# A change to a kernel

A Trainium2 kernel in raw Bass. Each change is traced through the code before it is run; then its result is given, and at the end why.

## The inputs

From the reference program:

~~~python
kernel_name = 'mk_sandwich_d1_jaxref_r8_15763e'
_drawn_inputs = setup_inputs
def setup_inputs(seed: int=0):
    np.random.seed(seed)
    _w = jnp.asarray
    def _L0_attn_setup():
        import jax, jax.numpy as jnp
        import numpy as np
        import math
        B, S, D = (4, 256, 128)
        H = 16
        HD = D // H
        DL = 32
        LAMBDA_DECAY = 0.01
        key = jax.random.key(seed)
        ks = jax.random.split(key, 8)
        sc = lambda fan_in: 1.0 / math.sqrt(fan_in)
        return {'x': jax.random.normal(ks[0], (B, S, D), dtype=jnp.float32), 'W_q': jax.random.normal(ks[1], (D, D), dtype=jnp.float32) * sc(D), 'W_k': jax.random.normal(ks[2], (D, D), dtype=jnp.float32) * sc(D), 'W_v': jax.random.normal(ks[3], (D, D), dtype=jnp.float32) * sc(D), 'W_o': jax.random.normal(ks[4], (D, D), dtype=jnp.float32) * sc(D), 'W_down_kv': jax.random.normal(ks[5], (D, DL), dtype=jnp.float32) * sc(D), 'W_up_k': jax.random.normal(ks[6], (DL, D), dtype=jnp.float32) * sc(DL), 'W_up_v': jax.random.normal(ks[7], (DL, D), dtype=jnp.float32) * sc(DL)}
    _L0_attn_in = _L0_attn_setup()
    def _L0_ffn_setup():
        import jax, jax.numpy as jnp
        import numpy as np
        DIM = 128
        HIDDEN = 384
        SCALE = 1.0 / 127.0
        def _dequant(w_int, dtype):
            return w_int.astype(dtype) * jnp.asarray(SCALE, dtype)
        key = jax.random.key(seed)
        k_x, k_g, k_u, k_d = jax.random.split(key, 4)
        x = jax.random.normal(k_x, (4, 256, DIM), dtype=jnp.float32)
        w_gate = jax.random.randint(k_g, (HIDDEN, DIM), -127, 128, dtype=jnp.int32)
        w_up = jax.random.randint(k_u, (HIDDEN, DIM), -127, 128, dtype=jnp.int32)
        w_down = jax.random.randint(k_d, (DIM, HIDDEN), -127, 128, dtype=jnp.int32)
        return {'x': x, 'w_gate': w_gate, 'w_up': w_up, 'w_down': w_down}
    _L0_ffn_in = _L0_ffn_setup()
    _d = {'L0_attn_x': _L0_attn_in['x'], 'L0_attn_W_q': _L0_attn_in['W_q'], 'L0_attn_W_k': _L0_attn_in['W_k'], 'L0_attn_W_v': _L0_attn_in['W_v'], 'L0_attn_W_o': _L0_attn_in['W_o'], 'L0_attn_W_down_kv': _L0_attn_in['W_down_kv'], 'L0_attn_W_up_k': _L0_attn_in['W_up_k'], 'L0_attn_W_up_v': _L0_attn_in['W_up_v'], 'L0_ffn_w_gate': _L0_ffn_in['w_gate'], 'L0_ffn_w_up': _L0_ffn_in['w_up'], 'L0_ffn_w_down': _L0_ffn_in['w_down']}
    _x0 = _d['L0_attn_x']
    _d['L0_attn_x'] = jax.random.normal(jax.random.fold_in(jax.random.key(seed), 1), (8, 512, 128), dtype=_x0.dtype)
    del _x0
    return _d
def setup_inputs(seed=0):
    import zlib
    import numpy as np
    out = dict(_drawn_inputs(seed))
    spreads = {}
    factors = {}
    for name, (base, spread) in spreads.items():
        noise = np.random.default_rng([zlib.crc32(name.encode()), seed]).standard_normal(out[name].shape)
        drawn = base * np.exp(spread * noise) if base else spread * noise
        out[name] = jnp.asarray(drawn.astype(out[name].dtype))
    for name, factor in factors.items():
        out[name] = (out[name] * factor).astype(out[name].dtype)
    return out
~~~

## The kernel

This version passes the check below.

~~~python
from contextlib import ExitStack
import concourse.bass as bass
from concourse import mybir
F32 = mybir.dt.float32
BF16 = mybir.dt.bfloat16
I32 = mybir.dt.int32
ALU = mybir.AluOpType
ACT = mybir.ActivationFunctionType
B, S, D = 8, 512, 128
H, HD, DL = 16, 8, 32
HID = 384
P = 128
T = S // P
J = HID // P
HG = 4
NG = H // HG
SLOTS = 2 * T * NG
GS = SLOTS // NG
DECAY = 0.01
SCORE_SCALE = 1.0 / float(D) ** 0.5
DEQUANT = 1.0 / 127.0
EPS = 1e-5
Q_PART = (0, 0, 0, 1, 1, 2)
K_PART = (0, 1, 2, 0, 1, 0)
ROWS = HD * len(Q_PART)
MAX_ROW = 2 * ROWS
ALL_ROWS = MAX_ROW + 3
QA, QB, KA, KB = range(4)
PRE = {1: ("xT", 0), 2: ("q", 0), 5: ("k", 0), 7: ("v", 0), 30: ("maxT", 0)}
ATT = {6: ("maxT", 1), 14: ("maxT", 2), 22: ("maxT", 3), 11: ("oT", 0), 19: ("oT", 1), 27: ("oT", 2)}
POST = {3: ("oT", 3), 4: ("aT", 0), 8: ("y", 0), 10: ("x1T", 0), 12: ("gate", 0), 13: ("up", 0),
        15: ("gate", 1), 16: ("up", 1), 17: ("gate", 2), 18: ("up", 2), 21: ("down", 0)}
MAX_TILES = (3, 3, 3, 3, 2, 2, 0, 0)
def started(n):
    return max(n, 0) if isinstance(n, int) else n
def runs(p):
    if not isinstance(p, int):
        return True, True, True
    return p + 1 < B, 0 <= p < B, p >= 1
def jobs(p):
    pre, att, post = runs(p)
    return {**(PRE if pre else {}), **(ATT if att else {}), **(POST if post else {})}
def job_number(p, slot):
    def whole(n):
        return min(n, B) if isinstance(n, int) else n
    before = len(PRE) * whole(p + 1) + len(ATT) * started(p) + len(POST) * started(p - 1)
    return before + sum(s <= slot for s in jobs(p))
def max_group(p, slot):
    return p * NG + slot // GS + 1
def has_max(p, slot):
    pre, att, _ = runs(p)
    return pre if slot // GS == NG - 1 else att
def wait(eng, sem, n):
    if isinstance(n, int) and n <= 0:
        return
    eng.wait_ge(sem, n)
def sandwich(nc, x, w_q, w_k, w_v, w_o, w_dkv, w_uk, w_uv, w_gate, w_up, w_down, out):
    with ExitStack() as ctx:
        def sb(name, shape, dt=F32):
            return ctx.enter_context(nc.sbuf_tensor(name, shape, dt))
        def psum(name, shape):
            return ctx.enter_context(nc.psum_tensor(name, shape, F32))
        def sem(name):
            return ctx.enter_context(nc.semaphore(name))
        spill = nc.dram_tensor("qk_parts", (P, 3, 4, S), BF16, kind="Internal").ap()
        score = psum("score", [P, 2, 2, S])
        rowscore = psum("rowscore", [P, 2, S])
        o_acc = psum("o_acc", [P, S])
        work = psum("work", [P, S])
        q_op = [sb(f"q_op{i}", [P, H, S], BF16) for i in range(2)]
        ka_op = [sb(f"ka_op{i}", [P, H, S], BF16) for i in range(2)]
        kb_op = [sb(f"kb_op{i}", [P, H, S], BF16) for i in range(2)]
        v_op = [sb(f"v_op{i}", [P, T, H, 32]) for i in range(2)]
        probs = sb("probs", [P, 4, 2, S])
        forms = sb("forms", [P, 4, S])
        parts = sb("parts", [P, 3, 4, S], BF16)
        qk = sb("qk", [P, 2, S])
        x_in = sb("x_in", [P, T, D])
        x_res = sb("x_res", [P, T, D])
        xn = sb("xn", [P, T, D])
        xn_t = sb("xn_t", [P, S])
        o_sb = sb("o_sb", [P, S])
        attn = sb("attn", [P, T, D])
        yn = sb("yn", [P, T, D])
        x1 = sb("x1", [P, T, D])
        x1n, x1n_t = attn, xn_t
        th = sb("th", [P, S])
        attn_t = th
        hid = sb("hid", [P, J, S])
        row_max = sb("row_max", [P, HG * T])
        max_junk = sb("max_junk", [P, 2, S], BF16)
        neg_max = sb("neg_max", [HG * T, 3, P], BF16)
        max_rest = sb("max_rest", [HG * T, P])
        den = sb("den", [P, T, HG])
        stats = [sb(f"stats{i}", [P, T, 6]) for i in range(4)]
        moments = [sb(f"moments{i}", [P, T, 2]) for i in range(4)]
        rstd = [sb(f"rstd{i}", [P, T]) for i in range(4)]
        ident = sb("ident", [P, P])
        minus_half = sb("minus_half", [P, T])
        grow = sb("grow", [P, 3, S])
        fix_row = sb("fix_row", [P, S + (T - 1) * P])
        fix_key = sb("fix_key", [P, P])
        wq_sb = sb("wq_sb", [P, D])
        wo_sb = sb("wo_sb", [P, D])
        wkv = sb("wkv", [P, 2, D])
        wd_sb = sb("wd_sb", [P, DL])
        wup = sb("wup", [DL, 2, D])
        wkv_sum_t = sb("wkv_sum_t", [P, D])
        lat_t = sb("lat_t", [DL, D])
        wkv_full = sb("wkv_full", [P, 2, D])
        w_int = xn[:, 0:J, :].bitcast(I32), x1n[:, 0:J, :].bitcast(I32), yn[:, 0:J, :].bitcast(I32)
        w_raw = forms[:, 0:3, 0:HID]
        wffn = sb("wffn", [P, 3, J, P])
        x_tiles = x.rearrange("b (t p) d -> b p t d", p=P)
        out_tiles = out.rearrange("b (t p) d -> b p t d", p=P)
        x_loaded, xres_loaded, stored = sem("x_loaded"), sem("xres_loaded"), sem("stored")
        w_loaded, spilled, operands_in, max_in = sem("w_loaded"), sem("spilled"), sem("operands_in"), sem("max_in")
        const_ready, exp_ready, grow_ready = sem("const_ready"), sem("exp_ready"), sem("grow_ready")
        dequantised, sum_ready = sem("dequantised"), sem("sum_ready")
        fold_done, fold_copied = sem("fold_done"), sem("fold_copied")
        turned, turned_copied = sem("turned"), sem("turned_copied")
        op_ones, v_zeroed, v_set = sem("op_ones"), sem("v_zeroed"), sem("v_set")
        job_done, job_read = sem("job_done"), sem("job_read")
        form_ready, part1_ready, rest1_ready = sem("form_ready"), sem("part1_ready"), sem("rest1_ready")
        part2_ready, part3_ready = sem("part2_ready"), sem("part3_ready")
        rstd_ready = [sem(f"rstd_ready_{n}") for n in ("x", "y", "x1", "f")]
        ln_step = [sem(f"ln_step_{n}") for n in ("x", "y", "x1", "f")]
        x1_ready = sem("x1_ready")
        tanh_ready, out_ready = sem("tanh_ready"), sem("out_ready")
        rowscore_ready, rowscore_used = sem("rowscore_ready"), sem("rowscore_used")
        neg1_ready, rest_ready, neg2_ready, neg3_ready = sem("neg1_ready"), sem("rest_ready"), sem("neg2_ready"), sem("neg3_ready")
        score_ready, fixed, shifted = sem("score_ready"), sem("fixed"), sem("shifted")
        exp_done, pv_done, o_copied = sem("exp_done"), sem("pv_done"), sem("o_copied")
        den_ready = sem("den_ready")
        passed = {e: sem(f"passed_{e}") for e in ("sp", "dve", "pool")}
        def wait_alone(eng, name, awaited, n):
            if isinstance(n, int):
                wait(eng, awaited, n)
            else:
                eng.wait_ge(awaited, n).then_inc(passed[name], 1)
        DMAS_IN = 4 * len(Q_PART)
        block = ctx.enter_context(nc.Block())
        def over_phases(phase):
            def engine(eng):
                phase(eng, -1, 1)
                phase(eng, 0, 0)
                with eng.Fori(0, (B - 2) // 2) as i:
                    phase(eng, i * 2 + 1, 1)
                    phase(eng, i * 2 + 2, 0)
                phase(eng, B - 1, 1)
                phase(eng, B, 0)
            return engine
        def batch_of(dram, b):
            return dram[bass.ds(b, 1)].rearrange("a p t d -> p (a t) d")
        def sync_phase(sp, p, par):
            pre, att, post = runs(p)
            j = p + 1
            nxt = 1 - par
            if post:
                wait_alone(sp, "sp", x1_ready, p - 1)
                sp.dma_start(x_res[:], batch_of(x_tiles, p - 1)).then_inc(xres_loaded, 16)
            if pre:
                wait_alone(sp, "sp", ln_step[0], 4 * j)
                sp.dma_start(x_in[:], batch_of(x_tiles, j)).then_inc(x_loaded, 16)
                wait_alone(sp, "sp", operands_in, 16 * DMAS_IN * j)
                for half in range(2):
                    wait_alone(sp, "sp", part3_ready, 2 * j + half + 1)
                    sp.dma_start(spill[:, :, 2 * half:2 * half + 2, :],
                                 parts[:, :, 2 * half:2 * half + 2, :]).then_inc(spilled, 16)
                    if half == 0:
                        wait_alone(sp, "sp", shifted, SLOTS * (j - 1))
                        wait_alone(sp, "sp", op_ones, 2)
                    wait_alone(sp, "sp", spilled, 16 * (2 * j + half + 1))
                    for s in range(len(Q_PART)):
                        for form in (QA, QB) if half == 0 else (KA, KB):
                            op = (q_op, q_op, ka_op, kb_op)[form][nxt]
                            row = HD * s + (ROWS if form in (QB, KB) else 0)
                            part = (Q_PART if half == 0 else K_PART)[s]
                            sp.dma_start(op[row:row + HD],
                                         spill[:, part, form, :].rearrange("(h d) t -> d h t", d=HD)
                                         ).then_inc(operands_in, 16)
            if post:
                wait_alone(sp, "sp", out_ready, p)
                sp.dma_start(batch_of(out_tiles, p - 1), x1[:]).then_inc(stored, 16)
        @block.sync
        def _(sp):
            for dst, src in ((wkv[:, 0, :], w_k), (wkv[:, 1, :], w_v), (wd_sb[:], w_dkv), (wup[:, 0, :], w_uk),
                             (wup[:, 1, :], w_uv), (wq_sb[:], w_q), (wo_sb[:], w_o),
                             (w_int[0], w_gate.rearrange("(j p) d -> p j d", p=P)),
                             (w_int[1], w_up.rearrange("(j p) d -> p j d", p=P)),
                             (w_int[2], w_down.rearrange("d (j p) -> d j p", p=P))):
                sp.dma_start(dst, src).then_inc(w_loaded, 16)
            over_phases(sync_phase)(sp)
            sp.wait_ge(stored, 16 * B)
            sp.wait_ge(spilled, 16 * 2 * B)
        def pe_phase(pe, p, par):
            pre, att, post = runs(p)
            j, nxt = p + 1, 1 - par
            todo = jobs(p)
            def scores(n):
                g, kt, pair = n // GS, n % GS // 2, n % 2
                if n == 0:
                    pe.wait_ge(operands_in, 16 * DMAS_IN * (p + 1))
                if n % GS == 0:
                    pe.wait_ge(max_in, 16 * 3 * (p * NG + g + 1))
                wait(pe, exp_done, SLOTS * p + n - 1)
                for i in range(2):
                    h = g * HG + 2 * pair + i
                    keys = slice(P * kt, P * kt + P)
                    bank = score[:, n % 2, i, :]
                    if kt < T - 1:
                        pe.matmul(bank[:, P * kt + P:S], ka_op[par][0:ALL_ROWS, h, keys],
                                  q_op[par][0:ALL_ROWS, h, P * kt + P:S], start=True, stop=True, skip_group_check=True)
                    if kt > 0:
                        pe.matmul(bank[:, 0:P * kt], kb_op[par][0:ALL_ROWS, h, keys],
                                  q_op[par][0:ALL_ROWS, h, 0:P * kt], start=True, stop=True, skip_group_check=True)
                    mm = pe.matmul(bank[:, keys], ka_op[par][0:MAX_ROW, h, keys], q_op[par][0:MAX_ROW, h, keys],
                                   start=True, stop=False, skip_group_check=True)
                mm.then_inc(score_ready, 1)
            def shift(n):
                g, kt, pair = n // GS, n % GS // 2, n % 2
                pe.wait_ge(fixed, SLOTS * p + n + 1)
                keys = slice(P * kt, P * kt + P)
                for i in range(2):
                    h = g * HG + 2 * pair + i
                    mm = pe.matmul(score[:, n % 2, i, keys], ka_op[par][MAX_ROW:ALL_ROWS, h, keys],
                                   q_op[par][MAX_ROW:ALL_ROWS, h, keys], start=False, stop=True, skip_group_check=True)
                mm.then_inc(shifted, 1)
            def row_scores(n):
                if not has_max(p, n):
                    return
                i0 = sum(MAX_TILES[:n % GS])
                mg = max_group(p, n)
                own = n // GS < NG - 1
                side, g = (par, n // GS + 1) if own else (nxt, 0)
                for i in range(i0, i0 + MAX_TILES[n % GS]):
                    if i == 0 and not own:
                        pe.wait_ge(operands_in, 16 * DMAS_IN * (j + 1))
                    wait(pe, rowscore_used, mg * HG * T + i - 1)
                    h, qt = g * HG + i // T, i % T
                    pe.matmul(rowscore[:, i % 2, :], q_op[side][0:MAX_ROW, h, P * qt:P * qt + P],
                              ka_op[side][0:MAX_ROW, h, :], start=True, stop=True).then_inc(rowscore_ready, 1)
            def weighted(n):
                g, kt = n // GS, n % GS // 2
                pe.wait_ge(exp_done, SLOTS * p + n + 2)
                if kt == 0:
                    wait(pe, o_copied, NG * p + g)
                for i in range(HG):
                    mm = pe.matmul(o_acc[32 * i:32 * i + 32, :], v_op[par][:, kt, g * HG + i, :],
                                   probs[:, (n + i // 2) % 4, i % 2, :], start=kt == 0, stop=kt == T - 1)
                mm.then_inc(pv_done, 1)
            def weighted_last():
                if not post:
                    return
                pe.wait_ge(exp_done, SLOTS * p)
                for i in range(HG):
                    mm = pe.matmul(o_acc[32 * i:32 * i + 32, :], v_op[nxt][:, T - 1, H - HG + i, :],
                                   probs[:, (SLOTS - 2 + i // 2) % 4, i % 2, :], start=False, stop=True)
                mm.then_inc(pv_done, 1)
            def turn(src):
                for t in range(T):
                    mm = pe.transpose(work[:, P * t:P * t + P], src(t), ident[:])
                return mm
            def job(kind, i, n):
                wait(pe, job_read, job_number(p, n) - 1)
                if kind == "xT":
                    pe.wait_ge(ln_step[0], 4 * (j + 1))
                    mm = turn(lambda t: xn[:, t, :])
                elif kind in "qk":
                    w = wq_sb[:] if kind == "q" else wkv_full[:, 0, :]
                    mm = pe.matmul(work[:], w, xn_t[:], start=True, stop=True)
                elif kind == "v":
                    for t in range(T):
                        mm = pe.matmul(work[:, P * t:P * t + P], xn_t[:, P * t:P * t + P], wkv_full[:, 1, :],
                                       start=True, stop=True)
                elif kind == "maxT":
                    pe.wait_ge(rowscore_used, HG * T * (max_group(p, n) + 1))
                    mm = pe.transpose(work[0:HG * T, 0:P], row_max[:], ident[:])
                elif kind == "oT":
                    pe.wait_ge(o_copied, NG * (p - 1 if i == 3 else p) + i + 1)
                    mm = turn(lambda t: o_sb[:, P * t:P * t + P])
                elif kind == "aT":
                    mm = turn(lambda t: attn[:, t, :])
                elif kind == "y":
                    for t in range(T):
                        mm = pe.matmul(work[:, P * t:P * t + P], attn_t[:, P * t:P * t + P], wo_sb[:],
                                       start=True, stop=True)
                elif kind == "x1T":
                    pe.wait_ge(ln_step[2], 4 * p)
                    mm = turn(lambda t: x1n[:, t, :])
                elif kind in ("gate", "up"):
                    mm = pe.matmul(work[:], wffn[:, 0 if kind == "gate" else 1, i, :], x1n_t[:], start=True, stop=True)
                else:
                    for t in range(T):
                        for k in range(J):
                            mm = pe.matmul(work[:, P * t:P * t + P], hid[:, k, P * t:P * t + P], wffn[:, 2, k, :],
                                           start=k == 0, stop=k == J - 1)
                mm.then_inc(job_done, 1)
            for n in range(SLOTS):
                if att:
                    scores(n)
                row_scores(n)
                if n in todo:
                    job(*todo[n], n)
                if att:
                    shift(n)
                if n == 0:
                    weighted_last()
                elif att and n % 2 == 0:
                    weighted(n - 2)
        @block.tensor
        def _(pe):
            pe.wait_ge(const_ready, 1)
            pe.wait_ge(sum_ready, 1)
            pe.transpose(score[:, 0, 0, 0:D], wkv[:, 0, :], ident[:]).then_inc(fold_done, 1)
            pe.wait_ge(fold_copied, 1)
            pe.matmul(score[0:DL, 0, 1, 0:D], wd_sb[:], wkv_sum_t[:], start=True, stop=True).then_inc(fold_done, 1)
            pe.wait_ge(fold_copied, 2)
            for i in range(2):
                mm = pe.matmul(score[:, 0, 0, D * i:D * i + D], lat_t[:], wup[:, i, :], start=True, stop=True)
            mm.then_inc(fold_done, 1)
            for m in range(3):
                pe.wait_ge(dequantised, m + 1)
                for k in range(J):
                    mm = pe.transpose(score[:, 1, m % 2, P * k:P * k + P] if m < 2 else o_acc[:, P * k:P * k + P],
                                      w_raw[:, m, P * k:P * k + P], ident[:])
                mm.then_inc(turned, 1)
            pe.wait_ge(fold_copied, 3)
            pe.wait_ge(turned_copied, 3)
            over_phases(pe_phase)(pe)
        def act_phase(act, p, par):
            pre, att, post = runs(p)
            j, nxt = p + 1, 1 - par
            todo = jobs(p)
            def first_part(half):
                f = slice(2 * half, 2 * half + 2)
                act.wait_ge(form_ready, 2 * j + half + 1)
                wait(act, spilled, 32 * j)
                nc.scalar.copy(parts[:, 0, f, :], forms[:, f, :]).then_inc(part1_ready, 1)
            def second_part(half):
                f = slice(2 * half, 2 * half + 2)
                act.wait_ge(rest1_ready, 2 * j + half + 1)
                nc.scalar.copy(parts[:, 1, f, :], forms[:, f, :]).then_inc(part2_ready, 1)
            for n in range(SLOTS):
                if att:
                    act.wait_ge(shifted, SLOTS * p + n + 1)
                    wait(act, pv_done, SLOTS // 2 * p + n // 2 - 1)
                    nc.scalar.activation(probs[:, n % 4], score[:, n % 2], ACT.Exp,
                                         scale=SCORE_SCALE).then_inc(exp_done, 1)
                if (post and n == 0) or (att and n and n % GS == 0):
                    act.wait_ge(pv_done, SLOTS // 2 * p + n // 2)
                    wait(act, job_done, job_number(p, n - 5) if n else job_number(p, 0))
                    nc.scalar.copy(o_sb[:], o_acc[:]).then_inc(o_copied, 1)
                if n % GS == GS - 1 and has_max(p, n):
                    own = n // GS < NG - 1
                    op, g = (q_op[par], n // GS + 1) if own else (q_op[nxt], 0)
                    act.wait_ge(neg3_ready, max_group(p, n) + 1)
                    for c in range(3):
                        act.dma_start(op[MAX_ROW + c:MAX_ROW + c + 1, g * HG:(g + 1) * HG, :]
                                      .rearrange("p h (q t) -> p (h q) t", q=T), neg_max[:, c, :]).then_inc(max_in, 16)
                if pre:
                    if n == 5:
                        first_part(0)
                    elif n == 7:
                        second_part(0)
                    elif n == 9:
                        first_part(1)
                    elif n == 12:
                        second_part(1)
                if n not in todo:
                    continue
                kind, i = todo[n]
                if kind in ("xT", "q", "k", "v", "aT", "x1T", "gate"):
                    act.wait_ge(job_done, job_number(p, n))
                if kind == "xT":
                    nc.scalar.copy(xn_t[:], work[:]).then_inc(job_read, 1)
                elif kind in ("q", "k"):
                    nc.scalar.copy(qk[:, 0 if kind == "q" else 1, :], work[:]).then_inc(job_read, 1)
                elif kind == "v":
                    wait(act, pv_done, SLOTS // 2 * (j - 1))
                    act.wait_ge(v_set, 2)
                    nc.scalar.copy(v_op[nxt][:, :, :, 0:HD],
                                   work[:].rearrange("p (t h d) -> p t h d", t=T, h=H)).then_inc(job_read, 1)
                elif kind == "aT":
                    nc.scalar.copy(attn_t[:], work[:]).then_inc(job_read, 1)
                elif kind == "x1T":
                    nc.scalar.copy(x1n_t[:], work[:]).then_inc(job_read, 1)
                elif kind == "gate":
                    nc.scalar.activation(th[:], work[:], ACT.Tanh, scale=0.5).then_inc(tanh_ready, 1)
        @block.scalar
        def _(act):
            act.wait_ge(exp_ready, 3)
            nc.scalar.activation(grow[:, 0, :], grow[:, 0, :], ACT.Exp, scale=-DECAY)
            nc.scalar.activation(grow[:, 2, :], grow[:, 2, :], ACT.Exp, scale=-DECAY)
            nc.scalar.activation(grow[:, 1, :], grow[:, 1, :], ACT.Exp, scale=DECAY)
            nc.scalar.activation(fix_row[:], fix_row[:], ACT.Exp, scale=2 * DECAY)
            nc.scalar.activation(fix_key[:], fix_key[:], ACT.Exp, scale=2 * DECAY).then_inc(grow_ready, 1)
            act.wait_ge(fold_done, 1)
            nc.scalar.copy(wkv_sum_t[:], score[:, 0, 0, 0:D]).then_inc(fold_copied, 1)
            act.wait_ge(fold_done, 2)
            nc.scalar.copy(lat_t[:], score[0:DL, 0, 1, 0:D]).then_inc(fold_copied, 1)
            act.wait_ge(fold_done, 3)
            nc.scalar.copy(wkv_full[:], score[:, 0, 0, 0:2 * D].rearrange("p (i d) -> p i d", i=2)).then_inc(fold_copied, 1)
            for m in range(3):
                act.wait_ge(turned, m + 1)
                src = score[:, 1, m, 0:HID] if m < 2 else o_acc[:, 0:HID]
                nc.scalar.copy(wffn[:, m], src.rearrange("p (j q) -> p j q", j=J)).then_inc(turned_copied, 1)
            over_phases(act_phase)(act)
        def dve_phase(dve, p, par):
            pre, att, post = runs(p)
            j = p + 1
            todo = jobs(p)
            def layer_norm(src, dst, which, b, done):
                step, st, mo, rs = ln_step[which], stats[which], moments[which], rstd[which]
                per = 4 if done is step else 3
                for t in range(T):
                    ins = nc.vector.bn_stats(st[:, t, :], src(t))
                ins.then_inc(step, 1)
                wait_alone(dve, "dve", step, per * b + 1)
                for t in range(T):
                    ins = nc.vector.bn_aggr(mo[:, t, :], st[:, t, :])
                ins.then_inc(step, 1)
                dve.wait_ge(step, per * b + 2)
                nc.vector.tensor_scalar(rs[:], mo[:, :, 1], EPS, None, ALU.add).then_inc(step, 1)
                dve.wait_ge(rstd_ready[which], b + 1)
                for t in range(T):
                    ins = nc.vector.tensor_scalar(dst[:, t, :], src(t), mo[:, t, 0:1], rs[:, t:t + 1],
                                                  ALU.subtract, ALU.mult)
                ins.then_inc(done, 1)
            def fix(n):
                kt = n % GS // 2
                dve.wait_ge(score_ready, SLOTS * p + n + 1)
                block_ = score[:, n % 2, :, P * kt:P * kt + P]
                nc.vector.tensor_tensor(block_, block_, fix_key[:, None, :].broadcast_to([P, 2, P]),
                                        ALU.mult).then_inc(fixed, 1)
            def maxima(n):
                if not has_max(p, n):
                    return
                i0, mg = sum(MAX_TILES[:n % GS]), max_group(p, n)
                for i in range(i0, i0 + MAX_TILES[n % GS]):
                    wait_alone(dve, "dve", rowscore_ready, mg * HG * T + i + 1)
                    nc.vector.tensor_tensor_reduce(out=max_junk[:, i % 2, :], in0=rowscore[:, i % 2, :], in1=fix_row[:, P * (T - 1 - i % T):P * (T - 1 - i % T) + S],
                                                   scale=1.0, scalar=-3.0e38, op0=ALU.mult, op1=ALU.max,
                                                   accum_out=row_max[:, i:i + 1]).then_inc(rowscore_used, 1)
            def heads_out(g, done_groups):
                sums = work[:].rearrange("p (t i c) -> p t i c", t=T, i=HG)
                nc.vector.reciprocal(den[:], sums[:, :, :, HD]).then_inc(den_ready, 1)
                dve.wait_ge(den_ready, done_groups + 1)
                dst = attn[:, :, g * HG * HD:(g + 1) * HG * HD].rearrange("p t (i d) -> p t i d", i=HG)
                nc.vector.tensor_tensor(dst, sums[:, :, :, 0:HD], den[:, :, :, None].broadcast_to([P, T, HG, HD]),
                                        ALU.mult).then_inc(job_read, 1)
            def tile(buf):
                return lambda t: buf[:, P * t:P * t + P]
            for n in range(SLOTS):
                if att:
                    fix(n)
                maxima(n)
                if pre and n == 0:
                    dve.wait_ge(x_loaded, 16 * (j + 1))
                    wait(dve, job_done, job_number(p, 0))
                    layer_norm(lambda t: x_in[:, t, :], xn, 0, j, ln_step[0])
                if post and n == 9:
                    dve.wait_ge(x1_ready, p)
                    layer_norm(lambda t: x1[:, t, :], x1n, 2, p - 1, ln_step[2])
                if n not in todo:
                    continue
                kind, i = todo[n]
                number = job_number(p, n)
                if kind in ("maxT", "oT", "y", "up", "down"):
                    dve.wait_ge(job_done, number)
                if kind == "maxT":
                    mg = max_group(p, n)
                    raw = work[0:HG * T, 0:P]
                    wait(dve, max_in, 48 * mg)
                    nc.vector.tensor_scalar(neg_max[:, 0, :], raw, -1.0, None, ALU.mult).then_inc(neg1_ready, 1)
                    dve.wait_ge(neg1_ready, mg + 1)
                    nc.vector.scalar_tensor_tensor(out=max_rest[:], in0=raw, scalar=-1.0, in1=neg_max[:, 0, :],
                                                   op0=ALU.mult, op1=ALU.subtract).then_inc(job_read, 1)
                elif kind == "oT":
                    heads_out(i, NG * (p - 1 if i == 3 else p) + i)
                elif kind == "y":
                    layer_norm(tile(work), yn, 1, p - 1, job_read)
                elif kind == "gate":
                    dve.wait_ge(tanh_ready, J * (p - 1) + i + 1)
                    nc.vector.scalar_tensor_tensor(out=th[:], in0=th[:], scalar=1.0, in1=work[:],
                                                   op0=ALU.add, op1=ALU.mult).then_inc(job_read, 1)
                elif kind == "up":
                    dve.wait_ge(job_read, number - 1)
                    nc.vector.tensor_tensor(hid[:, i, :], th[:], work[:], ALU.mult).then_inc(job_read, 1)
                elif kind == "down":
                    layer_norm(tile(work), yn, 3, p - 1, job_read)
        @block.vector
        def _(dve):
            dve.wait_ge(w_loaded, 16 * 10)
            nc.vector.tensor_tensor(wkv[:, 0, :], wkv[:, 0, :], wkv[:, 1, :], ALU.add).then_inc(sum_ready, 1)
            for m in range(3):
                nc.vector.tensor_scalar(w_raw[:, m, :].rearrange("p (j d) -> p j d", j=J), w_int[m], DEQUANT,
                                        0.5 if m == 2 else 1.0, ALU.mult, ALU.mult).then_inc(dequantised, 1)
            dve.wait_ge(const_ready, 3)
            nc.vector.tensor_scalar(fix_row[:], fix_row[:], 0.0, None, ALU.min).then_inc(exp_ready, 1)
            nc.vector.tensor_scalar(fix_key[:], fix_key[:], 0.0, None, ALU.min).then_inc(exp_ready, 1)
            for i in range(2):
                nc.vector.memset(ka_op[i][0:MAX_ROW].rearrange("p h t -> p (h t)").bitcast(F32), 0.0)
                nc.vector.memset(kb_op[i][0:MAX_ROW].rearrange("p h t -> p (h t)").bitcast(F32), 0.0)
                nc.vector.memset(ka_op[i][MAX_ROW:ALL_ROWS], 1.0)
                nc.vector.memset(kb_op[i][MAX_ROW:ALL_ROWS], 1.0).then_inc(op_ones, 1)
            dve.wait_ge(grow_ready, 1)
            over_phases(dve_phase)(dve)
        def pool_phase(pool, p, par):
            pre, att, post = runs(p)
            j = p + 1
            def form(half):
                f = slice(2 * half, 2 * half + 2)
                pool.wait_ge(job_read, job_number(p, 5 if half else 2))
                wait(pool, part3_ready, 2 * j)
                nc.gpsimd.tensor_tensor(forms[:, f, :], qk[:, half:half + 1, :].broadcast_to([P, 2, S]),
                                        grow[:, half and 1 or 0:(half and 1 or 0) + 2, :],
                                        ALU.mult).then_inc(form_ready, 1)
            def rest(half):
                f = slice(2 * half, 2 * half + 2)
                pool.wait_ge(part1_ready, 2 * j + half + 1)
                nc.gpsimd.tensor_tensor(forms[:, f, :], forms[:, f, :], parts[:, 0, f, :],
                                        ALU.subtract).then_inc(rest1_ready, 1)
            def third_part(half):
                f = slice(2 * half, 2 * half + 2)
                pool.wait_ge(part2_ready, 2 * j + half + 1)
                nc.gpsimd.tensor_tensor(parts[:, 2, f, :], forms[:, f, :], parts[:, 1, f, :],
                                        ALU.subtract).then_inc(part3_ready, 1)
            def inverse_root(which, b):
                pool.wait_ge(ln_step[which], (4 if which in (0, 2) else 3) * b + 3)
                nc.gpsimd.tensor_tensor(rstd[which][:], rstd[which][:], minus_half[:], ALU.pow).then_inc(rstd_ready[which], 1)
            for n in range(SLOTS):
                if pre and n == 0:
                    inverse_root(0, j)
                if pre and n == 3:
                    form(0)
                if pre and n == 5:
                    rest(0)
                if n % GS == 6 and has_max(p, n):
                    mg = max_group(p, n)
                    wait_alone(pool, "pool", job_read, job_number(p, n))
                    nc.gpsimd.tensor_copy(neg_max[:, 1, :], max_rest[:]).then_inc(neg2_ready, 1)
                    pool.wait_ge(neg2_ready, mg + 1)
                    nc.gpsimd.tensor_tensor(neg_max[:, 2, :], max_rest[:], neg_max[:, 1, :],
                                            ALU.subtract).then_inc(neg3_ready, 1)
                if pre and n == 6:
                    form(1)
                if post and n == 8:
                    inverse_root(1, p - 1)
                    pool.wait_ge(xres_loaded, 16 * p)
                    pool.wait_ge(job_read, job_number(p, 8))
                    wait(pool, stored, 16 * (p - 1))
                    nc.gpsimd.tensor_tensor(x1[:], yn[:], x_res[:], ALU.add).then_inc(x1_ready, 1)
                if post and n == 9:
                    inverse_root(2, p - 1)
                if pre and n == 10:
                    rest(1)
                if pre and n == 11:
                    third_part(0)
                if pre and n == 13:
                    third_part(1)
                if post and n == 21:
                    inverse_root(3, p - 1)
                    pool.wait_ge(job_read, job_number(p, 21))
                    nc.gpsimd.tensor_tensor(x1[:], yn[:], x1[:], ALU.add).then_inc(out_ready, 1)
        @block.gpsimd
        def _(pool):
            nc.gpsimd.memset(minus_half[:], -0.5)
            nc.gpsimd.memset(ident[:], 0.0).then_inc(v_zeroed, 1)
            pool.wait_ge(v_zeroed, 1)
            nc.gpsimd.affine_select(out=ident[:], in_=ident[:], compare_op=ALU.not_equal, fill=1.0, base=0,
                                    pattern=[[-1, P]], channel_multiplier=1).then_inc(const_ready, 1)
            nc.gpsimd.iota(fix_row[:], pattern=[[-1, S + (T - 1) * P]], base=(T - 1) * P, channel_multiplier=1,
                           allow_small_or_imprecise_dtypes=True).then_inc(const_ready, 1)
            nc.gpsimd.iota(fix_key[:], pattern=[[1, P]], base=0, channel_multiplier=-1,
                           allow_small_or_imprecise_dtypes=True).then_inc(const_ready, 1)
            nc.gpsimd.iota(grow[:], pattern=[[0, 3], [1, S]], base=-(S // 2), channel_multiplier=0,
                           allow_small_or_imprecise_dtypes=True).then_inc(exp_ready, 1)
            for i in range(2):
                nc.gpsimd.memset(v_op[i][:], 0.0).then_inc(v_zeroed, 1)
                pool.wait_ge(v_zeroed, i + 2)
                nc.gpsimd.memset(v_op[i][:, :, :, HD:HD + 1], 1.0).then_inc(v_set, 1)
            pool.wait_ge(grow_ready, 1)
            pool.wait_ge(turned, 3)
            over_phases(pool_phase)(pool)
INPUTS = ("L0_attn_x", "L0_attn_W_q", "L0_attn_W_k", "L0_attn_W_v", "L0_attn_W_o", "L0_attn_W_down_kv",
          "L0_attn_W_up_k", "L0_attn_W_up_v", "L0_ffn_w_gate", "L0_ffn_w_up", "L0_ffn_w_down")
def kernel(**inputs):
    import numpy as np
    import concourse.bacc as bacc
    from concourse.bass_utils import run_bass_kernel_spmd
    nc = bacc.Bacc("TRN2", target_bir_lowering=False, num_devices=1)
    arrays, args = {}, []
    for name in INPUTS:
        a = np.ascontiguousarray(inputs[name])
        arrays[name] = a
        args.append(nc.dram_tensor(name, a.shape, mybir.dt.from_np(a.dtype), kind="ExternalInput").ap())
    out = nc.dram_tensor("out", (B, S, D), F32, kind="ExternalOutput").ap()
    sandwich(nc, *args, out)
    result = run_bass_kernel_spmd(nc, [arrays], core_ids=[0])
    return result.results[0]["out"]
~~~

## The check

Each version is built for the chip and then run in the instruction-level simulator with its race detector on. The run must end, and the outputs must be finite and agree with the reference within bounds. A version can fail by a data race, a semaphore race, a deadlock, NaN or inf, wrong values, a read of memory that it has not written, or a refusal by the build. The simulator fills memory that was never written with NaN and refuses most reads of bytes that still belong to an earlier tile.

## Change 1, to the kernel above

~~~diff
--- before.py
+++ after.py
@@ -25,11 +25,13 @@
 ROWS = HD * len(Q_PART)
 MAX_ROW = 2 * ROWS
 ALL_ROWS = MAX_ROW + 3
+TWO_ONES = 0x3F803F80
 QA, QB, KA, KB = range(4)
-PRE = {1: ("xT", 0), 2: ("q", 0), 5: ("k", 0), 7: ("v", 0), 30: ("maxT", 0)}
-ATT = {6: ("maxT", 1), 14: ("maxT", 2), 22: ("maxT", 3), 11: ("oT", 0), 19: ("oT", 1), 27: ("oT", 2)}
-POST = {3: ("oT", 3), 4: ("aT", 0), 8: ("y", 0), 10: ("x1T", 0), 12: ("gate", 0), 13: ("up", 0),
-        15: ("gate", 1), 16: ("up", 1), 17: ("gate", 2), 18: ("up", 2), 21: ("down", 0)}
+PRE = {2: ("xT", 0), 4: ("q", 0), 7: ("k", 0), 10: ("v", 0), 30: ("maxT", 0)}
+ATT = {6: ("maxT", 1), 14: ("maxT", 2), 22: ("maxT", 3), 11: ("oT", 0), 21: ("oT", 1), 26: ("oT", 2)}
+POST = {3: ("oT", 3), 5: ("aT", 0), 8: ("y", 0), 13: ("x1T", 0), 15: ("gate", 0), 17: ("up", 0),
+        18: ("gate", 1), 20: ("up", 1), 23: ("gate", 2), 25: ("up", 2), 27: ("down", 0)}
+SLOT = {job: slot for part in (PRE, ATT, POST) for slot, job in part.items()}
 MAX_TILES = (3, 3, 3, 3, 2, 2, 0, 0)
 def started(n):
     return max(n, 0) if isinstance(n, int) else n
@@ -83,7 +85,7 @@
         attn = sb("attn", [P, T, D])
         yn = sb("yn", [P, T, D])
         x1 = sb("x1", [P, T, D])
-        x1n, x1n_t = attn, xn_t
+        x1n, x1n_t = x_res, xn_t
         th = sb("th", [P, S])
         attn_t = th
         hid = sb("hid", [P, J, S])
@@ -157,7 +159,7 @@
             j = p + 1
             nxt = 1 - par
             if post:
-                wait_alone(sp, "sp", x1_ready, p - 1)
+                wait_alone(sp, "sp", job_done, job_number(p - 1, SLOT["x1T", 0]) if not isinstance(p, int) or p > 1 else 0)
                 sp.dma_start(x_res[:], batch_of(x_tiles, p - 1)).then_inc(xres_loaded, 16)
             if pre:
                 wait_alone(sp, "sp", ln_step[0], 4 * j)
@@ -300,10 +302,10 @@
                 if att:
                     scores(n)
                 row_scores(n)
+                if att:
+                    shift(n)
                 if n in todo:
                     job(*todo[n], n)
-                if att:
-                    shift(n)
                 if n == 0:
                     weighted_last()
                 elif att and n % 2 == 0:
@@ -349,7 +351,7 @@
                                          scale=SCORE_SCALE).then_inc(exp_done, 1)
                 if (post and n == 0) or (att and n and n % GS == 0):
                     act.wait_ge(pv_done, SLOTS // 2 * p + n // 2)
-                    wait(act, job_done, job_number(p, n - 5) if n else job_number(p, 0))
+                    wait(act, job_done, job_number(p, SLOT["oT", n // GS - 2] if n > GS else 3 if n else 0))
                     nc.scalar.copy(o_sb[:], o_acc[:]).then_inc(o_copied, 1)
                 if n % GS == GS - 1 and has_max(p, n):
                     own = n // GS < NG - 1
@@ -359,13 +361,13 @@
                         act.dma_start(op[MAX_ROW + c:MAX_ROW + c + 1, g * HG:(g + 1) * HG, :]
                                       .rearrange("p h (q t) -> p (h q) t", q=T), neg_max[:, c, :]).then_inc(max_in, 16)
                 if pre:
-                    if n == 5:
+                    if n == 6:
                         first_part(0)
-                    elif n == 7:
+                    elif n == 9:
                         second_part(0)
-                    elif n == 9:
+                    elif n == 11:
                         first_part(1)
-                    elif n == 12:
+                    elif n == 14:
                         second_part(1)
                 if n not in todo:
                     continue
@@ -410,9 +412,9 @@
             pre, att, post = runs(p)
             j = p + 1
             todo = jobs(p)
-            def layer_norm(src, dst, which, b, done):
+            def norm_statistics(src, which, b):
                 step, st, mo, rs = ln_step[which], stats[which], moments[which], rstd[which]
-                per = 4 if done is step else 3
+                per = 4 if which in (0, 2) else 3
                 for t in range(T):
                     ins = nc.vector.bn_stats(st[:, t, :], src(t))
                 ins.then_inc(step, 1)
@@ -422,6 +424,8 @@
                 ins.then_inc(step, 1)
                 dve.wait_ge(step, per * b + 2)
                 nc.vector.tensor_scalar(rs[:], mo[:, :, 1], EPS, None, ALU.add).then_inc(step, 1)
+            def norm_apply(src, dst, which, b, done):
+                mo, rs = moments[which], rstd[which]
                 dve.wait_ge(rstd_ready[which], b + 1)
                 for t in range(T):
                     ins = nc.vector.tensor_scalar(dst[:, t, :], src(t), mo[:, t, 0:1], rs[:, t:t + 1],
@@ -454,14 +458,26 @@
             for n in range(SLOTS):
                 if att:
                     fix(n)
+                if pre and n == 1:
+                    norm_apply(lambda t: x_in[:, t, :], xn, 0, j, ln_step[0])
+                if post and n == 9:
+                    norm_apply(tile(work), yn, 1, p - 1, job_read)
+                if post and n == 12:
+                    norm_apply(lambda t: x1[:, t, :], x1n, 2, p - 1, ln_step[2])
+                if post and n == 28:
+                    norm_apply(tile(work), yn, 3, p - 1, job_read)
                 maxima(n)
                 if pre and n == 0:
                     dve.wait_ge(x_loaded, 16 * (j + 1))
                     wait(dve, job_done, job_number(p, 0))
-                    layer_norm(lambda t: x_in[:, t, :], xn, 0, j, ln_step[0])
-                if post and n == 9:
+                    norm_statistics(lambda t: x_in[:, t, :], 0, j)
+                if post and n == 11:
                     dve.wait_ge(x1_ready, p)
-                    layer_norm(lambda t: x1[:, t, :], x1n, 2, p - 1, ln_step[2])
+                    norm_statistics(lambda t: x1[:, t, :], 2, p - 1)
+                if todo.get(n - 1, ("", 0))[0] == "gate":
+                    dve.wait_ge(tanh_ready, J * (p - 1) + todo[n - 1][1] + 1)
+                    nc.vector.scalar_tensor_tensor(out=th[:], in0=th[:], scalar=1.0, in1=work[:],
+                                                   op0=ALU.add, op1=ALU.mult).then_inc(job_read, 1)
                 if n not in todo:
                     continue
                 kind, i = todo[n]
@@ -479,16 +495,12 @@
                 elif kind == "oT":
                     heads_out(i, NG * (p - 1 if i == 3 else p) + i)
                 elif kind == "y":
-                    layer_norm(tile(work), yn, 1, p - 1, job_read)
-                elif kind == "gate":
-                    dve.wait_ge(tanh_ready, J * (p - 1) + i + 1)
-                    nc.vector.scalar_tensor_tensor(out=th[:], in0=th[:], scalar=1.0, in1=work[:],
-                                                   op0=ALU.add, op1=ALU.mult).then_inc(job_read, 1)
+                    norm_statistics(tile(work), 1, p - 1)
                 elif kind == "up":
                     dve.wait_ge(job_read, number - 1)
                     nc.vector.tensor_tensor(hid[:, i, :], th[:], work[:], ALU.mult).then_inc(job_read, 1)
                 elif kind == "down":
-                    layer_norm(tile(work), yn, 3, p - 1, job_read)
+                    norm_statistics(tile(work), 3, p - 1)
         @block.vector
         def _(dve):
             dve.wait_ge(w_loaded, 16 * 10)
@@ -502,8 +514,9 @@
             for i in range(2):
                 nc.vector.memset(ka_op[i][0:MAX_ROW].rearrange("p h t -> p (h t)").bitcast(F32), 0.0)
                 nc.vector.memset(kb_op[i][0:MAX_ROW].rearrange("p h t -> p (h t)").bitcast(F32), 0.0)
-                nc.vector.memset(ka_op[i][MAX_ROW:ALL_ROWS], 1.0)
-                nc.vector.memset(kb_op[i][MAX_ROW:ALL_ROWS], 1.0).then_inc(op_ones, 1)
+                for op in (ka_op, kb_op):
+                    ins = nc.vector.memset(op[i][MAX_ROW:ALL_ROWS].rearrange("p h t -> p (h t)").bitcast(I32), TWO_ONES)
+                ins.then_inc(op_ones, 1)
             dve.wait_ge(grow_ready, 1)
             over_phases(dve_phase)(dve)
         def pool_phase(pool, p, par):
@@ -511,7 +524,7 @@
             j = p + 1
             def form(half):
                 f = slice(2 * half, 2 * half + 2)
-                pool.wait_ge(job_read, job_number(p, 5 if half else 2))
+                pool.wait_ge(job_read, job_number(p, SLOT["k" if half else "q", 0]))
                 wait(pool, part3_ready, 2 * j)
                 nc.gpsimd.tensor_tensor(forms[:, f, :], qk[:, half:half + 1, :].broadcast_to([P, 2, S]),
                                         grow[:, half and 1 or 0:(half and 1 or 0) + 2, :],
@@ -532,10 +545,8 @@
             for n in range(SLOTS):
                 if pre and n == 0:
                     inverse_root(0, j)
-                if pre and n == 3:
+                if pre and n == 5:
                     form(0)
-                if pre and n == 5:
-                    rest(0)
                 if n % GS == 6 and has_max(p, n):
                     mg = max_group(p, n)
                     wait_alone(pool, "pool", job_read, job_number(p, n))
@@ -543,25 +554,28 @@
                     pool.wait_ge(neg2_ready, mg + 1)
                     nc.gpsimd.tensor_tensor(neg_max[:, 2, :], max_rest[:], neg_max[:, 1, :],
                                             ALU.subtract).then_inc(neg3_ready, 1)
-                if pre and n == 6:
-                    form(1)
+                if pre and n == 7:
+                    rest(0)
                 if post and n == 8:
                     inverse_root(1, p - 1)
+                if post and n == 9:
                     pool.wait_ge(xres_loaded, 16 * p)
                     pool.wait_ge(job_read, job_number(p, 8))
                     wait(pool, stored, 16 * (p - 1))
                     nc.gpsimd.tensor_tensor(x1[:], yn[:], x_res[:], ALU.add).then_inc(x1_ready, 1)
-                if post and n == 9:
+                if pre and n == 9:
+                    form(1)
+                if post and n == 11:
                     inverse_root(2, p - 1)
-                if pre and n == 10:
+                if pre and n == 12:
                     rest(1)
-                if pre and n == 11:
                     third_part(0)
-                if pre and n == 13:
+                if pre and n == 15:
                     third_part(1)
-                if post and n == 21:
+                if post and n == 27:
                     inverse_root(3, p - 1)
-                    pool.wait_ge(job_read, job_number(p, 21))
+                if post and n == 28:
+                    pool.wait_ge(job_read, job_number(p, 27))
                     nc.gpsimd.tensor_tensor(x1[:], yn[:], x1[:], ALU.add).then_inc(out_ready, 1)
         @block.gpsimd
         def _(pool):
~~~

### Trace

1. The hunks in order.
- `TWO_ONES` is added, the tables PRE, ATT and POST move slots, and `SLOT` maps a job to its slot.
- `x1n` moves from `attn` to `x_res`, and `w_int[1]` moves with it.
- SP's wait before the `x_res` load becomes a `job_done` count.
- PE runs `shift(n)` before `job`.
- ACT changes the `o_sb` wait and the slots of first_part and second_part.
- DVE splits `layer_norm` into statistics and apply, with apply placed before `maxima(n)`. The gate product moves to slot n+1.
- The ones memset becomes an I32 memset.
- Pool moves form, rest, third_part, inverse_root and the two residual adds.

2. Memset operand. `op[i][MAX_ROW:ALL_ROWS]` is partitions 96 to 98, and 16*512 bf16 become 4096 int32 per partition. 0x3F803F80 is two bf16 1.0 patterns. Could an fp32 immediate round it? The value is below 2^30 and its low seven bits are zero, so 23 significant bits remain and fp32 holds it exactly. Both memsets precede `ins.then_inc(op_ones, 1)` on one queue, so the count still reaches 2.

3. SP's wait at p=1, which is symbolic inside Fori. `job_number(p-1, 13)` takes all tables: 5p + 6(p-1) + 11(p-2) + 10 = 22p-18. The ten are slots 2,4,7,10; 6,11; 3,5,8,13. At p=1 this is 4, met by xT, q, k, v of phase -1. Is the `w_int[1]` read in `x_res` ordered before that load? PE waited for `dequantised` 3 before its first job, so a job completion follows that read. At p=2 it gives 26; phases -1 and 0 hold 5+11=16 jobs, and x1T is the tenth of phase 1, so 26 is exact. At p=8 phase 7 lacks PRE: 40+42+66+6=154, matching PE's own integer count.

4. `x_res` as `x1n`. The load waits for x1T of the earlier phase, the last reader. Pool's `x1 = yn + x_res` waits `xres_loaded` 16p. DVE writes `x1n` at n=12, after `dve.wait_ge(x1_ready, p)` at n=11, so Pool's read is over. x1T waits `ln_step[2]` 4p, which is 4(p-1)+4 with b=p-1. Ordered on each side.

5. `attn` now holds only heads. aT at slot 5 reads it after oT3 at slot 3. The next writer, `heads_out(0)`, waits for job 11's completion, which follows aT's. The four groups write columns 0-31 through 96-127, so all 128 are written before the first aT in phase 1.

6. Work bank and `job_read`. y: statistics at DVE n=8 and apply at n=9 both read `work`; the increment sits on the last apply. The next PE job, at slot 10, 11 or 13, waits for it. down: 27, apply at 28, next job 30 where the phase has PRE. Gates at 15, 18, 23 are consumed by DVE at 16, 19, 24; ups come at 17, 20, 25, and no job occupies 16, 19 or 24. DVE waits `tanh_ready`, so ACT's read of the bank is over before DVE's. Can ACT and DVE increments of `job_read` meet out of order? `wait(pe, job_read, job_number(p, n) - 1)` serialises jobs, so no two are outstanding.

7. Shared `xn_t` and `th`. xT writes `xn_t` at 2, q/k/v read at 4, 7, 10; x1T rewrites at 13 after v's completion; the last up reads at 25, before the next phase's xT. `attn_t` is written at 5 and read by y at 8; tanh first writes at 15. Disjoint in time and ordered by jobs.

8. Split norm. `norm_statistics` keeps its step waits, with per 4 for norms 0 and 2 and 3 for 1 and 3, as Pool's `inverse_root` counts. The apply waits for `rstd_ready`, whose Pool instruction waits for the third step, so moments and rs are complete. xn at n=1: DVE waited at n=0 for all earlier jobs, so the earlier xT has read xn. PE's xT at slot 2 waits for all four steps. yn at n=28: DVE passed `x1_ready` at 11, so Pool has read yn; next phase's yn write waits for a Pool root issued after the second add.

9. Deadlock around an apply before `maxima(n)`. PE `row_scores(9)` needs maxima(9), which follows apply(1), which needs Pool n=8, which needs DVE statistics at n=8 and job 8, already issued. Does Pool reach n=8? form(0) at 5 needs ACT's q read at 4; n=6 needs maxT 6, whose sixteen maxima end at slot 5; rest(0) at 7 needs ACT first_part at 6. ACT's exp(6) needs shift(6), now before the job. At n=12 DVE needs Pool 11, which needs DVE 11, which needs Pool's add at 9, fed by DVE 9 and SP's load. Pool's form(1) at 9 needs ACT's k read at 7. At n=28 Pool 27 needs only DVE 27. No edge points to a later slot.

10. Parts pipeline: form(1) Pool 9, first_part(1) ACT 11, rest(1) Pool 12, second_part(1) ACT 14, third_part(1) Pool 15. For half 0: 5, 6, 7, 9, 12. third_part(0) reads forms 0:2 while rest(1) writes 2:4; they are disjoint, and `part2_ready` transitively covers rest(0). The Trainium skill page on GPSIMD warns that consecutive Pool instructions do not order the cores; these operate partition by partition, and the dependent ones carry waits. SP then loads operands, awaited at PE slot 24; SP's waits before that concern earlier work only.

11. `o_sb`: at n=8 the wait covers slot 3 (oT3), at 16 slot 11 (oT0), at 24 slot 21 (oT1), and at 0 the whole earlier phase, including oT2 at 26. oT jobs at 11, 21, 26 need copies at 8, 16, 24, all earlier. No overwrite precedes its transpose.

12. Shift before job: the shift waits `fixed`, produced by DVE after only slot n-1 work, whose PE jobs are already issued. The accumulation on the score bank keeps start then no-start, with only rowscore matmuls and those into the pair's other bank between.

13. Nothing found open. The riskiest access is the `x_res` reuse; SP's `job_done` wait at 22p-18 together with `x1_ready` closes it. The large integer memset is exact in fp32. The forecast is that the check is met.

Verdict before the run: it passes the check (chance of passing: 85 in 100).

### Result

The version passed the check.

## Why change 1 passed

A near version failed with a data race:

~~~text
RaceCondition: Single-core race (core 0)
WRITE(attn) without proper synchronization with prior op WRITE(attn) which is DVE instruction #357, but this WRITE is only synchronized with DVE instructions through #356.
Prior Instruction I-4833 : DVE TensorTensor wait:S[den_ready]>=R[DVE_tmp_4560] out=[dt.float32@attn_set:[[512, 128], [128, 4], [1, 32]]] in=[dt.float32@work_set:[[512, 128], [32, 16], [1, 8]], dt.float32@den_set:[[16, 128], [1, 16], [0, 8]]] op=AluOpType.mult  update:S[job_read]++1
[cut]
~~~

From that version to this one:

~~~diff
--- before.py
+++ after.py
@@ -86,5 +86,5 @@
         yn = sb("yn", [P, T, D])
         x1 = sb("x1", [P, T, D])
-        x1n, x1n_t = attn, xn_t
+        x1n, x1n_t = x_res, xn_t
         th = sb("th", [P, S])
         attn_t = th
@@ -160,5 +160,5 @@
             nxt = 1 - par
             if post:
-                wait_alone(sp, "sp", x1_ready, p - 1)
+                wait_alone(sp, "sp", job_done, job_number(p - 1, SLOT["x1T", 0]) if not isinstance(p, int) or p > 1 else 0)
                 sp.dma_start(x_res[:], batch_of(x_tiles, p - 1)).then_inc(xres_loaded, 16)
             if pre:
~~~

The riskiest point is the buffer of `x1n` once the slots move. Before the change the write of `x1n` into `attn` came at slot 9, `x1T` read it at 10, and `oT` 0 refilled `attn` only at 11; that order was the protection.

Now `heads_out` for `oT` 0 writes columns 0 to 31 of `attn` at slot 11, while the apply of norm 2 writes `x1n` at 12 and `x1T` reads it at 13. The line `x1n, x1n_t = x_res, xn_t` keeps the two apart.

The near version kept `attn`. Its message names a prior DVE TensorTensor writing 32 columns of `attn` from `work` and `den`, which is `heads_out`. The later WRITE is unnamed; likely it is the apply at slot 12, which waits for nothing that follows that product. With `attn` shared, a wait alone would not save the heads, since `x1n` overwrites them (values not run).

The new home also gets a new load wait: `job_number(p - 1, SLOT["x1T", 0])` makes the load of `x_res` wait until `x1T` of the phase before has read it. The old `x1_ready` wait covered only Pool's add. The rule comes from the message and the code: two writes of the same bytes of a buffer on DVE need between them a wait that covers the first, or an explicit drain.

On a chip. No chip run of this version is shown, and a pass in the simulator leaves that open.

The trace in hindsight. The forecast was right. Steps 3 to 5 decided it: the load of `x_res` waits for 22p-18 jobs (4 at p=1, 26 at p=2), and at p=8, where phase 7 has no PRE jobs, for 154, `x1_ready` covers Pool's read, and "`attn` now holds only heads". These counts hold on recount.

Step 5 states the separation without saying what it averts: `heads_out` at 11 would have met the `x1n` write at 12. The pass settles, for the simulator, the doubts of steps 2, 9 and 12 about the integer memset, deadlock and the earlier shift.

To carry over. When a schedule moves the use of a shared buffer past the slot where its other user refills it, list both users' write and read slots again. If the buffer is moved to a new home, check that the new home's next load waits for the moved reader.
